# A change to a kernel

A Trainium2 kernel in raw Bass. Each change is traced through the code before it is run; then its result is given, and at the end why.

## The inputs

The reference program's inputs, by name, type and shape:

~~~text
x: float32 [4, 256, 256]
ctx_1024: float32 [4, 256, 128]
g_xattn: float32 [2]
g_ffn: float32 [2]
L0_xattn_Wq: float32 [128, 128]
L0_xattn_bq: float32 [128]
L0_xattn_Wk: float32 [128, 128]
L0_xattn_bk: float32 [128]
L0_ffn_gate_w: float32 [1408, 256]
L0_ffn_down_w: float32 [256, 704]
L0_ffn_gate_norm_w: float32 [256]
L0_ffn_down_norm_w: float32 [704]
L1_xattn_Wq: float32 [256, 2048]
L1_xattn_Wk: float32 [128, 2048]
L1_xattn_Wv: float32 [128, 2048]
L1_xattn_Wo: float32 [2048, 256]
L1_xattn_gq: float32 [128]
L1_xattn_gk: float32 [128]
L1_ffn_gate_w: float32 [64, 256]
L1_ffn_gu_w: float32 [64, 128, 256]
L1_ffn_dp_w: float32 [64, 256, 64]
L1_ffn_sh_gate_w: float32 [64, 256]
L1_ffn_sh_up_w: float32 [64, 256]
L1_ffn_sh_down_w: float32 [256, 64]
L1_ffn_sh_gate1_w: float32 [1, 256]
~~~

## The kernel

This version passes the check below. Parts that the changes do not touch are left out, as marked.

~~~python
from contextlib import ExitStack
import concourse.bass as bass
from concourse import mybir
F32 = mybir.dt.float32
F32R = mybir.dt.float32r
BF16 = mybir.dt.bfloat16
ALU = mybir.AluOpType
ACT = mybir.ActivationFunctionType
AX = mybir.AxisListType
P = 128
BATCH, SEQ, HID, CDIM = 4, 256, 256, 128
TOK = BATCH * SEQ
TILES = TOK // P
KH = HID // P
INTER = 704
HALF = INTER // 2
KI = 6
TAIL = INTER - 5 * P
HEADS, D = 16, 128
PAIRS = HEADS // 2
GROUPS = PAIRS * BATCH
EXPERTS, TOPK, EI = 64, 8, 64
EPAIRS = EXPERTS // 2
LOGC = 66
# ... lines 25 to 31 stand in the diff
    with ExitStack() as ctx:
        def sb(name, shape, dt=F32):
            return ctx.enter_context(nc.sbuf_tensor(name, shape, dt))
        def sem(name):
            return ctx.enter_context(nc.semaphore(name))
        bank = [ctx.enter_context(nc.psum_tensor(f"bank{i}", [P, 512], F32)) for i in range(8)]
# ... lines 38 to 40 left out
        ident = sb("ident", [P, P])
        ident_b = sb("ident_b", [P, P], BF16)
# ... lines 43 to 45 left out
        minus_magic = sb("minus_magic", [P, 1])
# ... lines 47 to 55 left out
        mv = sb("mv", [P, TILES, 2])
        vare = sb("vare", [P, TILES])
        rstd = sb("rstd", [P, TILES])
# ... lines 59 to 107 left out
        l_hvo, l_out = sem("l_hvo"), sem("l_out")
        l_exp = [sem(f"l_exp{i}") for i in range(4)]
        pool_const = sem("pool_const")
        v_const, g_ctx = sem("v_const"), sem("g_ctx")
        a_ctx, a_tg = sem("a_ctx"), sem("a_tg")
        v_link = sem("v_link")
        link_n = [0]
        def link(dve, ins):
            link_n[0] += 1
# ... lines 117 to 124 stand in the diff
        def sf(name, shape, dt=F32):
            return bctx.enter_context(nc.sbuf_tensor(name, shape, dt))
        ctxT_raw = sf("ctxT_raw", [P, TOK])
# ... lines 128 to 147 stand in the diff
        qkA = flat[:, 0:2 * TOK].rearrange("p (i n) -> p i n", i=2)
# ... lines 149 to 173 stand in the diff
        a_exp, a_Thi, a_rawQ, a_sqQ, a_rawK, a_hiQ, a_hiK, a_Ohi, a_Mhi, a_Whi = (sem(n) for n in (
            "a_exp", "a_Thi", "a_rawQ", "a_sqQ", "a_rawK", "a_hiQ", "a_hiK", "a_Ohi", "a_Mhi", "a_Whi"))
        v_max, v_shift_c, v_Tlo, v_Y, v_inv, v_Qlo, v_Klo, v_sqK, v_mk, v_mq, v_Olo, v_Mlo, v_gk = (
            sem(n) for n in ("v_max", "v_shift_c", "v_Tlo", "v_Y", "v_inv", "v_Qlo", "v_Klo", "v_sqK", "v_mk",
                             "v_mq", "v_Olo", "v_Mlo", "v_gk"))
        g_rk, g_rq, g_kn, g_att, g_Wlo = sem("g_rk"), sem("g_rq"), sem("g_kn"), sem("g_att"), sem("g_Wlo")
        dctx = ExitStack()
        def sd(name, shape, dt=F32):
            return dctx.enter_context(nc.sbuf_tensor(name, shape, dt))
        gate_s = sd("gate_s", [P, 2, 512])
        prod = sd("prod", [P, 2, 512])
        inter = sd("inter", [P, 2, 512])
        inter_hi, inter_lo = sd("inter_hi", [P, 2, 512], F32R), sd("inter_lo", [P, 2, 512], F32R)
        w_all = sd("w_all", [P, 4, 512])
        e_more = sd("e_more", [P, 768])
        s_hi, s_lo = sd("s_hi", [P, 2, KH, EI], F32R), sd("s_lo", [P, 2, KH, EI], F32R)
        sdn_hi, sdn_lo = sd("sdn_hi", [EI, HID], F32R), sd("sdn_lo", [EI, HID], F32R)
        xT_end = sd("xT_end", [P, KH, TOK])
        final = sd("final", [P, 2, 2, 512])
        dctx.close()
        t_log, v_log, v_shift, a_wexp, v_wt, t_xT, a_xT, g_rw, a_rw, g_Elo = (sem(n) for n in (
            "t_log", "v_log", "v_shift", "a_wexp", "v_wt", "t_xT", "a_xT", "g_rw", "a_rw", "g_Elo"))
        t_wk, a_wk, l_wrows = sem("t_wk"), sem("a_wk"), sem("l_wrows")
        l_wall = [sem(f"l_wall{i}") for i in range(4)]
        t_G, t_U, t_W, t_D, t_F, a_silu, a_Ihi, a_Ehi, v_mul1, v_mul2, v_Ilo, v_Elo, v_out = (sem(n) for n in (
# ... lines 199 to 202 left out
        SBK, TBK, OBK, YBK, QBK, KBK = [0, 1], [2, 3], 4, 5, 6, 7
# ... lines 204 to 220 left out
        def _(sp):
# ... lines 222 to 234 left out
            sp.dma_start(g2[:, :], norm_g2.partition_broadcast(P)).then_inc(l_g2, 16)
# ... lines 236 to 240 left out
            def load_qk(p):
                sp.wait_ge(g_Wlo, p - 1)
                sp.dma_start(raw[:, p % 2, :], head_qk[p]).then_inc(l_hqk[p % 2], 16)
# ... lines 244 to 255 stand in the diff
                sp.dma_start(e_raw(q), expert_w[q]).then_inc(l_exp[q], 16)
            def spread_rows(r, e, t):
                for h in range(2):
                    row = w_rows[bass.ds(e * 2 + h, 1), t * 512:(t + 1) * 512].rearrange("a n -> (a n)")
                    sp.dma_start(w_all[h * EI:(h + 1) * EI, r, :],
# ... lines 261 to 311 left out
        def _(pool):
# ... lines 313 to 319 left out
            def power(k, src, dst, n):
                pool.wait_ge(v_pow, k + 1)
                pool.tensor_tensor(dst, src, minus_half[:, 0:n], ALU.pow).then_inc(g_pow, 1)
            def low_w(p):
                pool.wait_ge(a_Whi, p + 1)
                pool.tensor_tensor(w_lo(p), raw[:, p % 2, :], f(w_hi(p)), ALU.subtract).then_inc(g_Wlo, 1)
# ... lines 326 to 334 left out
            pool.tensor_tensor(ctx_lo[:, :, :], ctx_raw[:, :, :], f(ctx_hi[:, :, :]), ALU.subtract).then_inc(g_ctx, 1)
            power(1, tinyB[:, 0, :], tinyB[:, 1, :], TILES)
            low_w(2)
            low_w(3)
            pool.wait_ge(l_g2, 16)
            for i in range(TILES):
                pool.wait_ge(v_h1, 2 * i + 2)
                pool.tensor_tensor(w2[:, i, :], h_raw[:, i % 2, :], g2[:, :], ALU.mult).then_inc(g_w2, 1)
# ... lines 343 to 349 stand in the diff
                pool.tensor_tensor(rk[:, :], msq[:, 4:8], minus_half[:, 0:4], ALU.pow).then_inc(g_rk, 1)
                pool.wait_ge(g_rk, n + 1)
                k = k_raw[:, n % 2, :, :, :].rearrange("p t h d -> p (t h) d")
                pool.tensor_tensor(k, k, rk[:, :].unsqueeze(2).broadcast_to([P, 4, D]),
                                   ALU.mult).then_inc(g_kn, 1)
# ... lines 355 to 358 left out
            def normalise_att(n, h):
                pool.wait_ge(v_inv, n * 2 + h + 1)
                a = att[:, n % 2, h, :, :]
# ... lines 362 to 373 stand in the diff
            for g in range(GROUPS):
                n = g + 4
                if n - 1 < GROUPS:
                    rms_k(n - 1)
                if g + 1 < GROUPS:
                    for h in range(2):
# ... lines 380 to 405 stand in the diff
                                          u[:, 2 * j + t, k * P:(k + 1) * P], ident[:, :])
                mm.then_inc(t_u, 1)
# ... lines 408 to 460 left out
            mix(3)
            pe.wait_ge(a_abs, 3)
# ... lines 463 to 474 stand in the diff
                pe.wait_ge(a_gw, 1)
                if i >= 1:
                    pe.wait_ge(a_s1, i)
                for c in range(4):
                    if c == 2 and i >= 1:
                        pe.wait_ge(v_h1, 2 * i)
                    for k in range(KH):
                        mm = pe.matmul(bank[c][:, 0:HALF], qT[:, i % 2, k, :],
                                       gate_t[:, k, c * HALF:(c + 1) * HALF], start=k == 0, stop=k == KH - 1)
# ... lines 484 to 514 stand in the diff
                return split_mm(pe, out, lhs_hi[:, c:c + P], lhs_lo[:, c:c + P], w_hi(p)[:, w0:w0 + 256],
                                w_lo(p)[:, w0:w0 + 256], k == 0, last)
            def proj_q(n, bk=QBK, fresh=False):
                b, p = n // PAIRS, n % PAIRS
                if b == 0:
                    pe.wait_ge(g_Wlo, p + 1)
                if p == 0:
                    pe.wait_ge(c_u, 5 + b)
# ... lines 523 to 530 left out
            def proj_k(n, bk=KBK, fresh=False):
                b, p = n // PAIRS, n % PAIRS
                if b == 0:
                    pe.wait_ge(g_Wlo, p + 1)
                if not fresh:
                    wait(pe, a_rawK, n)
                    wait(pe, v_Klo, n - 1)
                for t in range(2):
                    mm = project(bank4(bk)[:, t, :], ctxT_hi, ctxT_lo, (2 * b + t) * P, p, 512, 0, True)
                mm.then_inc(t_K, 1)
            def turn_q(n, bk=QBK):
                pe.wait_ge(a_rawQ, n + 1)
                for h in range(2):
                    for t in range(2):
                        mm = pe.transpose(bank4(bk)[:, h, t * P:(t + 1) * P], q_raw[:, n % 2, t, h, :],
                                          ident[:, :])
                mm.then_inc(t_TQ, 1)
            def turn_k(n, bk=KBK):
                pe.wait_ge(g_kn, n + 1)
                for h in range(2):
                    for t in range(2):
                        mm = pe.transpose(bank4(bk)[:, h, t * P:(t + 1) * P], k_raw[:, n % 2, t, h, :],
                                          ident[:, :])
                mm.then_inc(t_TK, 1)
            def scores(n):
# ... lines 556 to 595 left out
            def fuse_vo(p, bk=KBK):
                pe.wait_ge(l_hvo, p * 16 + 16)
                for h in range(2):
                    mm = pe.matmul(bank4(bk)[:, h, :], wvo_raw[:, h * P:(h + 1) * P],
                                   wvo_raw[:, 256 + h * 256:512 + h * 256], start=True, stop=True)
                mm.then_inc(t_M, 1)
# ... lines 602 to 626 left out
            def gate_mm(par, t, bk, part, done):
                for k in range(KH):
                    c = part * 256 + k * P
                    mm = split_mm(pe, bank[bk][:, :], e_hi[:, par, c:c + P], e_lo[:, par, c:c + P],
                                  xnT_hi[:, k, t * 512:(t + 1) * 512], xnT_lo[:, k, t * 512:(t + 1) * 512],
                                  k == 0, k == KH - 1)
                mm.then_inc(done, 1)
            def experts_down(par, slot, t, s, start=False):
                pe.wait_ge(v_Ilo, s + 1)
                for hb in range(2):
                    c = 512 + hb * P
# ... lines 638 to 682 stand in the diff
                    scores(g + 1)
                if g + 2 < GROUPS:
                    pe.wait_ge(a_sqQ, 4 * min(n, GROUPS))
                    turn_q(g + 2)
                pe.wait_ge(a_rawK, min(n, GROUPS))
# ... lines 688 to 801 left out
        def _(act):
            def copy_rows(first, j, bk):
                act.wait_ge(t_u, first * 4 + j + 1)
                dst = xnT_hi if first else xT
                act.activation(dst[:, :, j * 256:(j + 1) * 256], bank4(bk), ACT.Copy).then_inc(
                    a_u if first else c_u, 1)
# ... lines 808 to 810 left out
            for i in range(2):
                for h in range(2):
                    act.wait_ge(t_qkA, 2 * i + h + 1)
                    act.activation(qkA[:, i, h * 512:(h + 1) * 512], bank[2 * i + h][:, :], ACT.Identity,
                                   bias=bqk[:, i:i + 1]).then_inc(a_qkA, 1)
# ... lines 816 to 826 left out
            def split_w(p):
                act.wait_ge(l_hqk[p % 2], (p // 2) * 16 + 16)
                act.activation(w_hi(p), raw[:, p % 2, :], ACT.Copy).then_inc(a_Whi, 1)
# ... lines 830 to 854 left out
            act.activation(hs[0:TAIL, 0, 0:HID], down_raw[0:TAIL, 5, :], ACT.Abs,
                           accum_out=absum[0:TAIL, 2:3]).then_inc(a_abs, 1)
            act.wait_ge(l_ctx, 16)
            act.activation(ctx_hi[:, :, :], ctx_raw[:, :, :], ACT.Copy).then_inc(a_ctx, 1)
            act.wait_ge(pool_const, 5)
            act.wait_ge(v_gr, 1)
# ... lines 861 to 873 stand in the diff
                if i + 1 < TILES:
                    copy_q1(i + 1)
                act.wait_ge(t_y1, i + 1)
                if i >= 2:
                    act.wait_ge(v_h1, 2 * (i - 1))
# ... lines 879 to 881 left out
                ins.then_inc(a_s1, 1)
                if i >= 1:
                    act.wait_ge(v_h1, 2 * i)
                    act.activation(junk[:, :], h_raw[:, (i - 1) % 2, :], ACT.Square,
                                   accum_out=sumh[:, i - 1:i]).then_inc(a_h1, 1)
                    act.wait_ge(a_h1, i)
            act.wait_ge(v_dr, 1)
            act.activation(down_t[0:TAIL, 5, :], down_raw[0:TAIL, 5, :], ACT.Identity,
                           bias=minus_magic[0:TAIL, 0:1])
            act.activation(down_t[:, 0:5, :], down_raw[:, 0:5, :], ACT.Identity,
                           bias=minus_magic[:, 0:1]).then_inc(a_dw, 1)
# ... lines 893 to 903 stand in the diff
                act.activation(q_raw[:, n % 2, :, :, :].rearrange("p t h d -> p (t h d)"), bank[bk][:, :],
                               ACT.Copy).then_inc(a_rawQ, 1)
            def square_q(n, bk=QBK):
                act.wait_ge(a_rawQ, n + 1)
                wait(act, v_mq, n - 1)
                for c in range(4):
                    sq = bank[bk][:, c * D:(c + 1) * D]
                    act.activation(sq, sq, ACT.Square,
                                   accum_out=ssq[:, n % 2, c:c + 1]).then_inc(a_sqQ, 1)
            def raw_k(n, bk=KBK):
                act.wait_ge(t_K, n + 1)
                wait(act, t_TK, n - 1)
                act.activation(k_raw[:, n % 2, :, :, :].rearrange("p t h d -> p (t h d)"), bank[bk][:, :],
                               ACT.Copy).then_inc(a_rawK, 1)
            def high_q(n, bk=QBK):
                act.wait_ge(t_TQ, n + 1)
                wait(act, t_S, n * 2 - 2)
                act.activation(qh[:, :, n % 2, :], bank4(bk), ACT.Copy).then_inc(a_hiQ, 1)
            def high_k(n, bk=KBK):
                act.wait_ge(t_TK, n + 1)
                wait(act, t_S, n * 2 - 2)
                act.activation(kh[:, :, n % 2, :], bank4(bk), ACT.Copy, scale=gk[:, 0:1]).then_inc(a_hiK, 1)
            def exps(n, h):
                act.wait_ge(v_shift_c, n + 1)
                wait(act, t_T, n * 2 - 2)
                for t in range(2):
                    act.activation(att[:, n % 2, h, t, :], bank4(SBK[h])[:, t, :], ACT.Exp,
                                   bias=shift[:, n % 2, h, t:t + 1], scale=rq[:, n % 4, t * 2 + h:t * 2 + h + 1],
                                   accum_out=rowsum[:, n % 2, h, t:t + 1]).then_inc(a_exp, 1)
            def high_m(p, bk=KBK):
                act.wait_ge(t_M, p + 1)
                act.activation(m_hi[:, p, :, :], bank4(bk), ACT.Copy, scale=tg[:, 1:2]).then_inc(a_Mhi, 1)
# ... lines 936 to 943 left out
            def keep_shared(half, bk):
                act.wait_ge(t_wk, half * 2 + 2)
                act.activation(shT[:, half * 512:half * 512 + 512], bank[bk][0:2, :], ACT.Copy).then_inc(a_wk, 1)
            def split_e(q):
                act.wait_ge(l_exp[q % 4], (q // 4) * 16 + 16)
                act.activation(e_hi[:, q % 4, :], e_raw(q % 4), ACT.Copy).then_inc(a_Ehi, 1)
            def silu(slot, s, rows=P):
                act.wait_ge(t_G, s + 1)
                wait(act, v_mul1, s - 1)
                act.activation(gate_s[0:rows, slot, :], bank[GB][0:rows, :], ACT.Silu).then_inc(a_silu, 1)
# ... lines 954 to 996 stand in the diff
                    high_q(g + 2)
                if g + 1 < PAIRS:
                    high_m(g + 1)
                if g in (19, 20):
                    copy_rows(2, g - 19, KBK)
# ... lines 1002 to 1017 left out
                if n < GROUPS:
                    square_q(n)
# ... lines 1020 to 1022 left out
                wait(act, t_Y, g * 2)
# ... lines 1024 to 1031 stand in the diff
                if g == 23:
                    weight_exps(0)
# ... lines 1034 to 1094 left out
            silu(1, 2 * EPAIRS + 1, EI)
            act.wait_ge(t_D, 2 * EPAIRS - 1)
# ... lines 1097 to 1105 stand in the diff
                link(dve, ins)
                for i in range(i0, i1):
                    ins = dve.bn_aggr(mv[:, i, :], stats[:, i, :])
                link(dve, ins)
            def ask_rstd(i0, i1):
                dve.tensor_scalar(vare[:, i0:i1], mv[:, i0:i1, 1], EPS, None, ALU.add).then_inc(v_pow, 1)
            def normalise(i0, i1):
                for i in range(i0, i1):
                    dve.tensor_scalar(u[:, i, :], x[:, i, :], mv[:, i, 0:1], rstd[:, i:i + 1], ALU.subtract,
                                      ALU.mult).then_inc(v_u, 1)
            def low_rows(first, j, bk):
                dve.wait_ge(a_u, (first - 1) * 4 + j + 1)
                c = slice(j * 256, (j + 1) * 256)
                dve.tensor_tensor(xnT_lo[:, :, c], bank4(bk), f(xnT_hi[:, :, c]),
                                  ALU.subtract).then_inc(c_u, 1)
# ... lines 1121 to 1124 left out
            dve.tensor_copy(ident_b[:, :], ident[:, :]).then_inc(v_const, 1)
            dve.tensor_copy(ones_r[:, :], ones[:, 0:EI]).then_inc(v_const, 1)
            def max_A(b):
                dve.wait_ge(t_eA, b + 1)
# ... lines 1129 to 1135 stand in the diff
            normalise(4, TILES)
            def norm_A(b):
# ... lines 1138 to 1172 left out
            T = tinyB
            dve.tensor_scalar(T[:, 0, :], mv[:, :, 1], 1.0 + EPS, EPS * EPS, ALU.mult, ALU.add).then_inc(v_pow, 1)
            dve.wait_ge(l_g1, 16)
            for i in range(TILES):
                ins = dve.scalar_tensor_tensor(w1[:, i, :], x[:, i, :], mv[:, i, 0:1], g1[:, :], ALU.subtract,
# ... lines 1178 to 1196 stand in the diff
                dve.tensor_reduce(amax2[:, i:i + 1], w2[:, i, :], AX.X, ALU.max,
                                  apply_absolute_value=True).then_inc(v_amax, 1)
            def scale_up(i):
                dve.tensor_scalar(w2[:, i, :], w2[:, i, :], T[:, 2, i:i + 1], MAGIC, ALU.mult,
                                  ALU.add).then_inc(v_r2, 1)
            def ask_rms2(i0, i1):
                dve.wait_ge(a_h1, i1)
                dve.tensor_scalar(T[:, 5, i0:i1], sumh[:, i0:i1], 1.0 / INTER, EPS, ALU.mult, ALU.add).then_inc(v_pow, 1)
# ... lines 1205 to 1211 stand in the diff
                link(dve, dve.scalar_tensor_tensor(T[:, 2, c], T[:, 7, c], 127.0, T[:, 6, c], ALU.mult, ALU.mult))
                link(dve, dve.tensor_scalar(T[:, 5, c], T[:, 3, c], 1.0 / 127.0, wsc[:, 1:2], ALU.mult, ALU.mult))
                link(dve, dve.tensor_scalar(T[:, 7, c], T[:, 5, c], tg[:, 2:3], None, ALU.mult))
            for i in range(TILES):
# ... lines 1216 to 1222 left out
                dve.wait_ge(t_z1, i + 1)
                if i >= 2:
                    dve.wait_ge(a_h1, i - 1)
                    dve.wait_ge(g_w2, i - 1)
                for c in range(2):
                    cs = slice(c * HALF, (c + 1) * HALF)
                    dve.scalar_tensor_tensor(h_raw[:, i % 2, cs], bank[2 + c][:, 0:HALF], T[:, 4, i:i + 1],
                                             silu_g[:, i % 2, cs], ALU.mult, ALU.mult).then_inc(v_h1, 1)
# ... lines 1231 to 1241 stand in the diff
            dve.tensor_scalar(gk[:, :], gqk_raw[:, 0:1], gqk_raw[:, 1:2], float(D) ** -0.5, ALU.mult,
# ... lines 1243 to 1272 stand in the diff
                                  ALU.subtract).then_inc(v_Qlo, 1)
            def low_k(n, bk=KBK):
                dve.wait_ge(a_hiK, n + 1)
                dve.scalar_tensor_tensor(kl[:, :, n % 2, :], bank4(bk), gk[:, 0:1], f(kh[:, :, n % 2, :]), ALU.mult,
                                         ALU.subtract).then_inc(v_Klo, 1)
            def mean_k(n):
                dve.wait_ge(a_rawK, n + 1)
# ... lines 1280 to 1293 left out
            def row_max(n, h):
                dve.wait_ge(t_S, n * 2 + h + 1)
                wait(dve, a_exp, n * 4 - 4)
                dve.tensor_reduce(rowmax[:, n % 2, h, :], bank4(SBK[h]), AX.X, ALU.max,
                                  negate=True).then_inc(v_max, 1)
            def row_shift(n):
                dve.wait_ge(v_max, n * 2 + 2)
                dve.wait_ge(g_rq, n + 1)
                dve.tensor_tensor(shift[:, n % 2, :, :], rowmax[:, n % 2, :, :],
                                  rq[:, n % 4, :].rearrange("p (t h) -> p h t", t=2), ALU.mult).then_inc(v_shift_c, 1)
# ... lines 1304 to 1317 left out
            def low_m(p, bk=KBK):
                dve.wait_ge(a_Mhi, p + 1)
                dve.scalar_tensor_tensor(m_lo[:, p, :, :], bank4(bk), tg[:, 1:2], f(m_hi[:, p, :, :]), ALU.mult,
                                         ALU.subtract).then_inc(v_Mlo, 1)
# ... lines 1322 to 1360 left out
            def times_shared(slot, s, t):
# ... lines 1362 to 1364 left out
                dve.tensor_tensor(inter[0:EI, slot, :], prod[0:EI, slot, :], bank[2][0:EI, :],
                                  ALU.mult).then_inc(v_mul2, 1)
            def times_loaded(slot, s, par, turn):
# ... lines 1368 to 1370 left out
                dve.tensor_tensor(inter[:, slot, :], prod[:, slot, :], w_all[:, par, :], ALU.mult).then_inc(v_mul2, 1)
            def low_inter(slot, s, rows=P):
# ... lines 1373 to 1400 stand in the diff
                    row_max(g + 1, 0)
                if g:
                    low_o(g - 1)
                if g + 1 < GROUPS:
                    row_max(g + 1, 1)
# ... lines 1406 to 1425 left out
                if g % PAIRS == 0 and g:
                    add_output(g // PAIRS - 1)
                if g == 17:
                    dve.wait_ge(v_Y, 2)
# ... lines 1430 to 1436 stand in the diff
                if g == 24:
                    weights(0)
# ... lines 1439 to 1460 left out
            def finish(t):
                for hb in range(2):
                    dve.wait_ge(t_F, 2 * t + hb + 1)
                    dve.scalar_tensor_tensor(final[:, hb, t, :], bank[ACC[hb][t]][:, :], tg[:, 3:4],
                                             xT_end[:, hb, t * 512:(t + 1) * 512], ALU.mult, ALU.add).then_inc(v_out, 1)
            for q in range(2, 16):
                step(q, q % 2, q, q + 2, q // 4)
                if q == 2:
                    tile_stats(4, 6)
                if q == 3:
# ... lines 1471 to 1477 stand in the diff
                if q in (6, 7):
                    low_rows(2, q - 4, TBK[q - 6])
# ... lines 1480 to 1558 left out
~~~

## The check

Each version is built for the chip and then run in the instruction-level simulator with its race detector on. The run must end, and the outputs must be finite and agree with the reference within bounds. A version can fail by a data race, a semaphore race, a deadlock, NaN or inf, wrong values, a read of memory that it has not written, or a refusal by the build. The simulator fills memory that was never written with NaN and refuses most reads of bytes that still belong to an earlier tile.

## Change 1, to the kernel above

~~~diff
--- before.py
+++ after.py
@@ -25,7 +25,7 @@
 EPS = 1e-5
 MAGIC = 12582912.0
 LOWEST = -3.0e38
-EARLY = 4
+EARLY = 5
 def flamingo_kernel(nc, x_tok, ctx_tok, ctxT, qk0, bias0, gains, gate_wT, down_wT, down_tail,
                     norm_g1, norm_g2, gqk, head_qk, head_vo, router_w, expert_w, shared_w,
                     shared_down, outT, w_rows):
@@ -117,8 +117,7 @@
             ins.then_inc(v_link, 1)
             dve.wait_ge(v_link, link_n[0])
         v_pow, g_pow = sem("v_pow"), sem("g_pow")
-        pow_n = [0]
-        v_u, t_u, a_u, c_u = sem("v_u"), sem("t_u"), sem("a_u"), sem("c_u")
+        v_u, g_u, t_u, a_u, c_u = sem("v_u"), sem("g_u"), sem("t_u"), sem("a_u"), sem("c_u")
         t_qkA, a_qkA, t_eA, v_mA, a_eA, v_nA, t_aA, a_aA, t_oA, v_xA = (sem(n) for n in (
             "t_qkA", "a_qkA", "t_eA", "v_mA", "a_eA", "v_nA", "t_aA", "a_aA", "t_oA", "v_xA"))
         bctx = ExitStack()
@@ -128,20 +127,18 @@
         ctx_raw = sf("ctx_raw", [P, TILES, CDIM])
         wqk0 = sf("wqk0", [P, 2, D])
         g1 = sf("g1", [P, HID])
-        g2 = sf("g2", [P, INTER])
         xT = sf("xT", [P, KH, TOK])
         gate_raw = sf("gate_raw", [P, KH, 2 * INTER])
+        w1 = sf("w1", [P, TILES, HID])
+        qT = sf("qT", [P, 2, KH, P], BF16)
+        gate_t = sf("gate_t", [P, KH, 2 * INTER], BF16)
+        g2 = sf("g2", [P, INTER])
+        hs = sf("hs", [P, 4, INTER])
         down_raw = sf("down_raw", [P, KI, HID])
-        gate_t = sf("gate_t", [P, KH, 2 * INTER], BF16)
+        junk = sf("junk", [P, INTER])
+        w2 = sf("w2", [P, TILES, INTER])
+        hT = sf("hT", [P, 2, KI, P], BF16)
         down_t = sf("down_t", [P, KI, HID], BF16)
-        w1 = sf("w1", [P, TILES, HID])
-        q1 = sf("q1", [P, TILES, HID], BF16)
-        qT = sf("qT", [P, 2, KH, P], BF16)
-        hs = sf("hs", [P, 4, INTER])
-        w2 = sf("w2", [P, TILES, INTER])
-        q2 = sf("q2", [P, 2, INTER], BF16)
-        hT = sf("hT", [P, 2, KI, P], BF16)
-        junk = sf("junk", [P, INTER])
         bctx.close()
         silu_g, h_raw = hs[:, 0:2, :], hs[:, 2:4, :]
         flat = w2[:, :, :].rearrange("p i n -> p (i n)")
@@ -149,25 +146,25 @@
         attA = flat[:, 2 * TOK:4 * TOK].rearrange("p (b m n) -> p b m n", b=BATCH, m=2)
         attT_A = flat[:, 4 * TOK:5 * TOK].rearrange("p (s j n) -> p s j n", s=2, j=2)
         a_abs, t_abs, a_gw, a_dw = sem("a_abs"), sem("t_abs"), sem("a_gw"), sem("a_dw")
-        v_q1, t_q1, a_q1, t_y1, t_z1, a_s1, v_h1, a_h1 = (sem(n) for n in (
-            "v_q1", "t_q1", "a_q1", "t_y1", "t_z1", "a_s1", "v_h1", "a_h1"))
-        v_r2, a_r2, t_q2, a_q2, t_y2, v_xB = (sem(n) for n in ("v_r2", "a_r2", "t_q2", "a_q2", "t_y2", "v_xB"))
+        t_q1, a_q1, t_y1, t_z1, a_s1, v_h1, a_h1 = (sem(n) for n in (
+            "t_q1", "a_q1", "t_y1", "t_z1", "a_s1", "v_h1", "a_h1"))
+        v_r2, t_q2, a_q2, t_y2, v_xB = (sem(n) for n in ("v_r2", "t_q2", "a_q2", "t_y2", "v_xB"))
         v_gr, v_dr, v_r1, v_amax, g_w2, v_abs = (sem(n) for n in ("v_gr", "v_dr", "v_r1", "v_amax", "g_w2", "v_abs"))
         cctx = ExitStack()
         def sc(name, shape, dt=F32):
             return cctx.enter_context(nc.sbuf_tensor(name, shape, dt))
-        back_hi = sc("back_hi", [P, PAIRS - EARLY, 768], F32R)
-        back_lo = sc("back_lo", [P, PAIRS - EARLY, 768], F32R)
-        m_hi, m_lo = sc("m_hi", [P, PAIRS, 2, HID], F32R), sc("m_lo", [P, PAIRS, 2, HID], F32R)
-        qh, ql = sc("qh", [P, 2, 2, SEQ], F32R), sc("ql", [P, 2, 2, SEQ], F32R)
-        kh, kl = sc("kh", [P, 2, 2, SEQ], F32R), sc("kl", [P, 2, 2, SEQ], F32R)
         q_raw = sc("q_raw", [P, 2, 2, 2, D])
         k_raw = sc("k_raw", [P, 2, 2, 2, D])
         k_sq = sc("k_sq", [P, 2, 2, D])
+        qh, ql = sc("qh", [P, 2, 2, SEQ], F32R), sc("ql", [P, 2, 2, SEQ], F32R)
+        kh, kl = sc("kh", [P, 2, 2, SEQ], F32R), sc("kl", [P, 2, 2, SEQ], F32R)
         att = sc("att", [P, 2, 2, 2, SEQ])
+        m_hi, m_lo = sc("m_hi", [P, PAIRS, 2, HID], F32R), sc("m_lo", [P, PAIRS, 2, HID], F32R)
         attT_hi = sc("attT_hi", [P, 2, 2, SEQ], F32R)
         attT_lo = sc("attT_lo", [P, 2, 2, SEQ], F32R)
         o_hi, o_lo = sc("o_hi", [P, 2, SEQ], F32R), sc("o_lo", [P, 2, SEQ], F32R)
+        back_hi = sc("back_hi", [P, PAIRS - EARLY, 768], F32R)
+        back_lo = sc("back_lo", [P, PAIRS - EARLY, 768], F32R)
         cctx.close()
         t_S, t_T, t_O, t_Y, t_Q, t_K, t_TQ, t_TK, t_M = (sem(n) for n in (
             "t_S", "t_T", "t_O", "t_Y", "t_Q", "t_K", "t_TQ", "t_TK", "t_M"))
@@ -244,12 +241,11 @@
             def load_vo(p):
                 sp.wait_ge(t_M, p)
                 sp.dma_start(wvo_raw[:, :], head_vo[p]).then_inc(l_hvo, 16)
-            for p in range(2, EARLY + 2):
+            for p in range(2, PAIRS - 1):
                 load_qk(p)
-            for p in range(1, EARLY - 1):
-                load_vo(p)
-                load_qk(p + EARLY + 1)
-            for p in range(EARLY - 1, PAIRS):
+            load_vo(1)
+            load_qk(PAIRS - 1)
+            for p in range(2, PAIRS):
                 load_vo(p)
             for q in range(2):
                 sp.wait_ge(g_Wlo, PAIRS - 1 + q)
@@ -343,7 +339,11 @@
                 if i == 4:
                     power(2, tinyB[:, 5, 0:4], tinyB[:, 6, 0:4], 4)
             power(3, tinyB[:, 5, 4:8], tinyB[:, 6, 4:8], 4)
-            power(4, vare[:, 0:2], rstd[:, 0:2], 2)
+            def normalise(i0, k):
+                pool.wait_ge(g_pow, k + 1)
+                for i in range(i0, i0 + 2):
+                    pool.tensor_scalar(u[:, i, :], x[:, i, :], mv[:, i, 0:1], rstd[:, i:i + 1], ALU.subtract,
+                                       ALU.mult).then_inc(g_u, 1)
             def rms_k(n):
                 pool.wait_ge(v_mk, n + 1)
                 wait(pool, g_kn, n)
@@ -362,12 +362,19 @@
                 pool.tensor_tensor(a, a, rowinv[:, n % 2, h, :].unsqueeze(2).broadcast_to([P, 2, SEQ]),
                                    ALU.mult).then_inc(g_att, 1)
             rms_k(0)
+            rms_k(1)
+            power(4, vare[:, 0:2], rstd[:, 0:2], 2)
+            normalise(0, 4)
             low_w(EARLY)
-            power(5, vare[:, 2:8], rstd[:, 2:8], 6)
-            rms_k(1)
+            power(5, vare[:, 2:4], rstd[:, 2:4], 2)
+            normalise(2, 5)
             rms_q(0)
             rms_k(2)
+            power(6, vare[:, 4:6], rstd[:, 4:6], 2)
+            normalise(4, 6)
             rms_q(1)
+            power(7, vare[:, 6:8], rstd[:, 6:8], 2)
+            normalise(6, 7)
             normalise_att(0, 0)
             normalise_att(0, 1)
             rms_q(2)
@@ -380,26 +387,26 @@
                         normalise_att(g + 1, h)
                 if n - 1 < GROUPS:
                     rms_q(n - 1)
-                if g + EARLY + 1 < PAIRS:
-                    low_w(g + EARLY + 1)
+                if g + EARLY < PAIRS:
+                    low_w(g + EARLY)
                 if g == 9:
                     pool.wait_ge(a_rw, 1)
                     pool.tensor_tensor(r_lo[:, :, :], r_raw[:, :, :], f(r_hi[:, :, :]), ALU.subtract).then_inc(g_rw, 1)
                 if g == 17:
-                    power(6, vare[:, 0:4], rstd[:, 0:4], 4)
+                    power(8, vare[:, 0:4], rstd[:, 0:4], 4)
                 if g in (27, 28):
                     q = g - 27
                     pool.wait_ge(a_Ehi, q + 1)
                     pool.tensor_tensor(e_lo[:, q, :], e_raw(q), f(e_hi[:, q, :]),
                                        ALU.subtract).then_inc(g_Elo, 1)
-            power(7, vare[:, 4:8], rstd[:, 4:8], 4)
+            power(9, vare[:, 4:8], rstd[:, 4:8], 4)
             pool.wait_ge(a_rw, 3)
             pool.tensor_tensor(s_lo[:, :, :, :], s_raw[:, :, :, :], f(s_hi[:, :, :, :]), ALU.subtract).then_inc(g_rw, 1)
             pool.tensor_tensor(sdn_lo[:, :], sdn_raw[:, :], f(sdn_hi[:, :]), ALU.subtract).then_inc(g_rw, 1)
         @block.tensor
         def _(pe):
             def turn_rows(first, j, bk):
-                pe.wait_ge(v_u, first * 8 + 2 * j + 2)
+                pe.wait_ge(*((v_u, 2 * j + 2), (g_u, 2 * j + 2), (v_u, 8 + 2 * j + 2))[first])
                 for k in range(KH):
                     for t in range(2):
                         mm = pe.transpose(bank4(bk)[:, k, t * P:(t + 1) * P],
@@ -463,12 +470,12 @@
             pe.wait_ge(v_xA, 4)
             sum_abs([(P, 1), (TAIL, 2)], 1)
             def turn_q1(i):
-                pe.wait_ge(v_q1, i + 1)
+                pe.wait_ge(v_r1, i + 1)
                 if i >= 2:
                     pe.wait_ge(a_q1, i - 1)
-                bk = bank[4 + i % 2][:, :].bitcast(BF16)
                 for k in range(KH):
-                    mm = pe.transpose(bk[:, k * P:(k + 1) * P], q1[:, i, k * P:(k + 1) * P], ident_b[:, :])
+                    mm = pe.transpose(bank[4 + i % 2][:, k * P:(k + 1) * P], w1[:, i, k * P:(k + 1) * P],
+                                      ident[:, :])
                 mm.then_inc(t_q1, 1)
             def gate_up(i):
                 pe.wait_ge(a_q1, i + 1)
@@ -484,31 +491,29 @@
                     if c == 1:
                         mm.then_inc(t_y1, 1)
                 mm.then_inc(t_z1, 1)
-            pe.wait_ge(v_const, 2)
             turn_q1(0)
             for i in range(TILES):
                 if i + 1 < TILES:
                     turn_q1(i + 1)
                 gate_up(i)
             def turn_q2(i):
-                pe.wait_ge(a_r2, i + 1)
-                if i >= 2:
-                    pe.wait_ge(a_q2, i - 1)
-                bk = bank[6 + i % 2][:, :].bitcast(BF16)
-                for k in range(KI):
-                    n = P if k < 5 else TAIL
-                    mm = pe.transpose(bk[0:n, k * P:(k + 1) * P], q2[:, i % 2, k * P:k * P + n], ident_b[:, :])
-                mm.then_inc(t_q2, 1)
-            def down(i):
-                pe.wait_ge(a_q2, i + 1)
-                pe.wait_ge(a_dw, 1)
+                pe.wait_ge(v_r2, i + 1)
                 if i >= 2:
                     pe.wait_ge(v_xB, i - 1)
                 else:
                     pe.wait_ge(a_q1, TILES)
                 for k in range(KI):
                     n = P if k < 5 else TAIL
-                    mm = pe.matmul(bank[4 + i % 2][:, 0:HID], hT[0:n, i % 2, k, :], down_t[0:n, k, :],
+                    bk, c = (4, k) if k < 4 else (2, k - 4)
+                    mm = pe.transpose(bank[bk + i % 2][0:n, c * P:(c + 1) * P], w2[:, i, k * P:k * P + n],
+                                      ident[:, :])
+                mm.then_inc(t_q2, 1)
+            def down(i):
+                pe.wait_ge(a_q2, i + 1)
+                pe.wait_ge(a_dw, 1)
+                for k in range(KI):
+                    n = P if k < 5 else TAIL
+                    mm = pe.matmul(bank[2 + i % 2][:, HID:2 * HID], hT[0:n, i % 2, k, :], down_t[0:n, k, :],
                                    start=k == 0, stop=k == KI - 1)
                 mm.then_inc(t_y2, 1)
             def project(out, lhs_hi, lhs_lo, c, p, w0, k, last):
@@ -638,45 +643,53 @@
                     mm = split_mm(pe, bank[ACC[hb][t]][:, :], e_hi[:, par, c:c + P], e_lo[:, par, c:c + P],
                                   inter_hi[:, slot, :], inter_lo[:, slot, :], start, False)
                 mm.then_inc(t_D, 1)
+            pe.wait_ge(g_ctx, 1)
+            pe.wait_ge(v_abs, 2)
+            proj_k(0, 7, True)
+            proj_k(1, 6, True)
+            pe.wait_ge(a_s1, TILES)
+            fuse_vo(0, 1)
             turn_q2(0)
-            for i in range(TILES):
-                if i + 1 < TILES:
-                    turn_q2(i + 1)
-                down(i)
-                if i == 4:
-                    pe.wait_ge(g_ctx, 1)
-                    proj_k(0, 0, True)
-                if i == 5:
-                    proj_k(1, 1, True)
-                if i == 6:
-                    turn_rows(1, 0, 2)
-            fuse_vo(0, 3)
-            pe.wait_ge(a_q2, TILES - 1)
-            proj_q(0, 6, True)
-            turn_k(0, 2)
+            turn_q2(1)
+            proj_k(2, 0, True)
+            down(0)
+            turn_k(0, 7)
+            down(1)
+            turn_q2(2)
+            turn_k(1, 6)
+            down(2)
+            turn_q2(3)
+            pe.wait_ge(v_Mlo, 1)
+            turn_rows(1, 0, 1)
+            down(3)
+            turn_q2(4)
+            pe.wait_ge(a_rawK, 3)
+            proj_q(0, 0, True)
+            pe.wait_ge(v_Klo, 1)
+            proj_q(1, 7, True)
+            down(4)
+            proj_k(3, 1, True)
+            turn_q2(5)
+            pe.wait_ge(a_sqQ, 4)
+            turn_q(0, 0)
+            pe.wait_ge(v_Klo, 2)
+            proj_q(2, 6, True)
+            down(5)
+            turn_q2(6)
+            pe.wait_ge(a_sqQ, 8)
+            turn_q(1, 7)
+            down(6)
+            turn_q2(7)
+            pe.wait_ge(a_rawK, 4)
+            scores(0)
+            pe.wait_ge(v_Qlo, 2)
+            proj_q(3, 7, True)
+            down(7)
+            pe.wait_ge(a_q2, TILES)
+            turn_rows(1, 1, 4)
+            turn_rows(1, 2, 5)
             pe.wait_ge(v_xB, TILES)
-            proj_k(2, 5, True)
-            proj_q(1, 4, True)
-            pe.wait_ge(v_Mlo, 1)
-            turn_k(1, 3)
-            pe.wait_ge(a_sqQ, 4)
-            turn_q(0, 6)
-            pe.wait_ge(a_q2, TILES)
-            proj_k(3, 7, True)
-            pe.wait_ge(a_rawK, 1)
-            proj_q(2, 0, True)
-            pe.wait_ge(v_Qlo, 1)
-            turn_q(1, 6)
-            pe.wait_ge(a_rawK, 2)
-            proj_q(3, 1, True)
-            pe.wait_ge(v_Klo, 1)
-            turn_rows(1, 1, 2)
-            pe.wait_ge(a_sqQ, 16)
-            scores(0)
-            pe.wait_ge(v_Klo, 2)
-            turn_rows(1, 2, 3)
-            pe.wait_ge(a_rawK, 3)
-            turn_rows(1, 3, 5)
+            turn_rows(1, 3, 2)
             for g in range(GROUPS):
                 n = g + 4
                 if g + 1 < GROUPS:
@@ -861,13 +874,14 @@
             act.activation(gate_t[:, :, :], gate_raw[:, :, :], ACT.Identity, bias=minus_magic[:, 0:1]).then_inc(a_gw, 1)
             split_w(2)
             split_w(3)
+            split_w(4)
             act.activation(spare[:, :], tg[:, 0:1], ACT.Silu)
             def copy_q1(i):
                 act.wait_ge(t_q1, i + 1)
                 if i >= 2:
                     act.wait_ge(t_z1, i - 1)
                 act.activation(qT[:, i % 2, :, :].rearrange("p k n -> p (k n)"),
-                               bank[4 + i % 2][:, :].bitcast(BF16)[:, 0:HID], ACT.Copy).then_inc(a_q1, 1)
+                               bank[4 + i % 2][:, 0:HID], ACT.Identity, bias=minus_magic[:, 0:1]).then_inc(a_q1, 1)
             act.wait_ge(a_abs, 3)
             copy_q1(0)
             for i in range(TILES):
@@ -893,11 +907,14 @@
             act.wait_ge(v_h1, 2 * TILES)
             act.activation(junk[:, :], h_raw[:, 1, :], ACT.Square,
                            accum_out=sumh[:, TILES - 1:TILES]).then_inc(a_h1, 1)
-            def round_q2(i):
-                act.wait_ge(v_r2, i + 1)
+            def copy_q2(i):
+                act.wait_ge(t_q2, i + 1)
                 if i >= 2:
-                    act.wait_ge(t_q2, i - 1)
-                act.activation(q2[:, i % 2, :], w2[:, i, :], ACT.Identity, bias=minus_magic[:, 0:1]).then_inc(a_r2, 1)
+                    act.wait_ge(t_y2, i - 1)
+                act.activation(hT[:, i % 2, 0:4, :].rearrange("p k n -> p (k n)"), bank[4 + i % 2][:, :],
+                               ACT.Identity, bias=minus_magic[:, 0:1])
+                act.activation(hT[:, i % 2, 4:6, :].rearrange("p k n -> p (k n)"), bank[2 + i % 2][:, 0:2 * P],
+                               ACT.Identity, bias=minus_magic[:, 0:1]).then_inc(a_q2, 1)
             def raw_q(n, bk=QBK):
                 act.wait_ge(t_Q, n + 1)
                 wait(act, t_TQ, n - 1)
@@ -954,43 +971,39 @@
             def high_inter(slot, s, rows=P):
                 act.wait_ge(v_mul2, s + 1)
                 act.activation(inter_hi[0:rows, slot, :], inter[0:rows, slot, :], ACT.Copy).then_inc(a_Ihi, 1)
-            round_q2(0)
-            for i in range(TILES):
-                if i + 1 < TILES:
-                    round_q2(i + 1)
-                act.wait_ge(t_q2, i + 1)
-                if i >= 2:
-                    act.wait_ge(t_y2, i - 1)
-                bk = bank[6 + i % 2][:, :].bitcast(BF16)
-                act.activation(hT[:, i % 2, 0:5, :].rearrange("p k n -> p (k n)"), bk[:, 0:5 * P], ACT.Copy)
-                act.activation(hT[0:TAIL, i % 2, 5, :], bk[0:TAIL, 5 * P:6 * P], ACT.Copy).then_inc(a_q2, 1)
-                if i == 6:
-                    raw_k(0, 0)
-            raw_k(1, 1)
-            split_w(EARLY)
             act.activation(spare[:, :], tg[:, 0:1], ACT.Exp)
-            copy_rows(1, 0, 2)
-            high_m(0, 3)
-            raw_q(0, 6)
-            square_q(0, 6)
-            raw_k(2, 5)
-            raw_q(1, 4)
+            raw_k(0, 7)
+            copy_q2(0)
+            raw_k(1, 6)
+            copy_q2(1)
+            high_m(0, 1)
             act.wait_ge(v_gk, 1)
-            high_k(0, 2)
-            square_q(1, 4)
-            high_q(0, 6)
-            raw_k(3, 7)
-            raw_q(2, 0)
-            high_k(1, 3)
-            square_q(2, 0)
-            high_q(1, 6)
-            raw_q(3, 1)
-            square_q(3, 1)
-            copy_rows(1, 1, 2)
+            high_k(0, 7)
+            copy_q2(2)
+            raw_k(2, 0)
+            high_k(1, 6)
+            copy_rows(1, 0, 1)
+            copy_q2(3)
+            raw_q(0, 0)
+            square_q(0, 0)
+            copy_q2(4)
+            raw_k(3, 1)
+            raw_q(1, 7)
+            square_q(1, 7)
+            high_q(0, 0)
+            copy_q2(5)
+            raw_q(2, 6)
+            copy_q2(6)
+            high_q(1, 7)
+            square_q(2, 6)
+            copy_q2(7)
             for h in range(2):
                 exps(0, h)
-            copy_rows(1, 2, 3)
-            copy_rows(1, 3, 5)
+            raw_q(3, 7)
+            square_q(3, 7)
+            copy_rows(1, 1, 4)
+            copy_rows(1, 2, 5)
+            copy_rows(1, 3, 2)
             for g in range(GROUPS):
                 n = g + 4
                 if g + 2 < GROUPS:
@@ -1024,8 +1037,8 @@
                 act.activation(o_hi[:, :, :], bank4(OBK), ACT.Copy).then_inc(a_Ohi, 1)
                 if n < GROUPS:
                     raw_k(n)
-                if g + EARLY + 1 < PAIRS:
-                    split_w(g + EARLY + 1)
+                if g + EARLY < PAIRS:
+                    split_w(g + EARLY)
                 if g == 8:
                     act.wait_ge(l_router, 16)
                     act.activation(r_hi[:, :, :], r_raw[:, :, :], ACT.Copy).then_inc(a_rw, 1)
@@ -1097,9 +1110,8 @@
             high_inter(1, 2 * EPAIRS + 1, EI)
         @block.vector
         def _(dve):
-            def ask_pow():
-                pow_n[0] += 1
-                dve.wait_ge(g_pow, pow_n[0])
+            def ask_pow(k):
+                dve.wait_ge(g_pow, k + 1)
             def tile_stats(i0, i1):
                 for i in range(i0, i1):
                     ins = dve.bn_stats(stats[:, i, :], x[:, i, :])
@@ -1129,7 +1141,7 @@
                 dve.tensor_reduce(nmA[:, b, :], bank4(b), AX.X, ALU.max, negate=True).then_inc(v_mA, 1)
             max_A(0)
             max_A(1)
-            ask_pow()
+            ask_pow(0)
             normalise(0, 4)
             max_A(2)
             max_A(3)
@@ -1178,19 +1190,15 @@
                                                ALU.mult)
             link(dve, ins)
             link(dve, dve.tensor_reduce(T[:, 3, :], w1[:, :, :], AX.X, ALU.max, apply_absolute_value=True))
-            ask_pow()
+            ask_pow(1)
             link(dve, dve.tensor_tensor(T[:, 5, :], T[:, 3, :], T[:, 1, :], ALU.mult))
             link(dve, dve.tensor_scalar(T[:, 6, :], T[:, 5, :], EPS, None, ALU.max))
             link(dve, dve.reciprocal(T[:, 7, :], T[:, 6, :]))
             link(dve, dve.scalar_tensor_tensor(T[:, 3, :], T[:, 7, :], 127.0, T[:, 1, :], ALU.mult, ALU.mult))
             dve.tensor_scalar(T[:, 4, :], T[:, 6, :], 1.0 / 127.0, wsc[:, 0:1], ALU.mult, ALU.mult)
-            for i in range(TILES + 1):
-                if i < TILES:
-                    dve.tensor_scalar(w1[:, i, :], w1[:, i, :], T[:, 3, i:i + 1], MAGIC, ALU.mult,
-                                      ALU.add).then_inc(v_r1, 1)
-                if i:
-                    dve.wait_ge(v_r1, i)
-                    dve.tensor_scalar(q1[:, i - 1, :], w1[:, i - 1, :], MAGIC, None, ALU.subtract).then_inc(v_q1, 1)
+            for i in range(TILES):
+                dve.tensor_scalar(w1[:, i, :], w1[:, i, :], T[:, 3, i:i + 1], MAGIC, ALU.mult,
+                                  ALU.add).then_inc(v_r1, 1)
             weight_scale(1, INTER * HID)
             def absmax(i):
                 dve.wait_ge(g_w2, i + 1)
@@ -1205,7 +1213,7 @@
             def scales2(i0, i1):
                 c = slice(i0, i1)
                 dve.wait_ge(v_amax, i1)
-                ask_pow()
+                ask_pow(2 + i0 // 4)
                 link(dve, dve.tensor_tensor(T[:, 2, c], T[:, 6, c], amax2[:, c], ALU.mult))
                 link(dve, dve.tensor_scalar(T[:, 3, c], T[:, 2, c], EPS, None, ALU.max))
                 link(dve, dve.reciprocal(T[:, 7, c], T[:, 3, c]))
@@ -1231,11 +1239,11 @@
                 if i == TILES - 1:
                     scales2(0, 4)
                     scale_up(0)
+                    scale_up(1)
                 if i:
                     absmax(i - 1)
                 if i == 4:
                     ask_rms2(0, 4)
-            scale_up(1)
             absmax(TILES - 1)
             ask_rms2(4, 8)
             dve.wait_ge(l_gqk, 16)
@@ -1243,30 +1251,14 @@
                               ALU.mult).then_inc(v_gk, 1)
             def add_down(i):
                 dve.wait_ge(t_y2, i + 1)
-                dve.scalar_tensor_tensor(x[:, i, :], bank[4 + i % 2][:, 0:HID], T[:, 7, i:i + 1], x[:, i, :],
+                dve.scalar_tensor_tensor(x[:, i, :], bank[2 + i % 2][:, HID:2 * HID], T[:, 7, i:i + 1], x[:, i, :],
                                          ALU.mult, ALU.add).then_inc(v_xB, 1)
-            for i in range(TILES + 2):
-                if i == 2:
-                    scales2(4, 8)
-                if i + 2 < TILES:
-                    scale_up(i + 2)
-                if i >= 2:
-                    add_down(i - 2)
-                if i == 4:
-                    dve.wait_ge(v_xB, 2)
-                    tile_stats(0, 2)
-                    ask_rstd(0, 2)
-                if i == 6:
-                    ask_pow()
-                    normalise(0, 2)
-                    dve.wait_ge(v_xB, 4)
-                    tile_stats(2, 4)
-                if i == 8:
-                    dve.wait_ge(v_xB, 6)
-                    tile_stats(4, 6)
-            dve.wait_ge(v_xB, TILES)
-            tile_stats(6, TILES)
-            ask_rstd(2, TILES)
+            def add_stats(j):
+                add_down(2 * j)
+                add_down(2 * j + 1)
+                dve.wait_ge(v_xB, 2 * j + 2)
+                tile_stats(2 * j, 2 * j + 2)
+                ask_rstd(2 * j, 2 * j + 2)
             def low_q(n, bk=QBK):
                 dve.wait_ge(a_hiQ, n + 1)
                 dve.tensor_tensor(ql[:, :, n % 2, :], bank4(bk), f(qh[:, :, n % 2, :]),
@@ -1373,28 +1365,37 @@
                 dve.wait_ge(a_Ihi, s + 1)
                 dve.tensor_tensor(inter_lo[0:rows, slot, :], inter[0:rows, slot, :], f(inter_hi[0:rows, slot, :]),
                                   ALU.subtract).then_inc(v_Ilo, 1)
-            low_rows(1, 0, 2)
-            low_m(0, 3)
+            scale_up(2)
             mean_k(0)
+            scale_up(3)
+            add_stats(0)
             mean_k(1)
-            ask_pow()
-            normalise(2, TILES)
+            scales2(4, 8)
+            scale_up(4)
+            low_m(0, 1)
+            low_k(0, 7)
+            scale_up(5)
+            add_stats(1)
+            low_k(1, 6)
+            low_rows(1, 0, 1)
+            scale_up(6)
+            mean_k(2)
             mean_q(0)
-            mean_k(2)
-            low_k(0, 2)
+            scale_up(7)
+            low_q(0, 0)
             mean_q(1)
-            low_q(0, 6)
-            low_k(1, 3)
+            add_stats(2)
+            low_q(1, 7)
+            row_max(0, 0)
+            row_max(0, 1)
+            row_shift(0)
+            add_stats(3)
             mean_q(2)
-            low_q(1, 6)
-            for h in range(2):
-                row_max(0, h)
-            row_shift(0)
-            low_rows(1, 1, 2)
             for h in range(2):
                 row_inverse(0, h)
-            low_rows(1, 2, 3)
-            low_rows(1, 3, 5)
+            low_rows(1, 1, 4)
+            low_rows(1, 2, 5)
+            low_rows(1, 3, 2)
             for g in range(GROUPS):
                 n = g + 4
                 if g + 1 < GROUPS:
@@ -1430,7 +1431,7 @@
                     tile_stats(0, 4)
                     ask_rstd(0, 4)
                 if g == 18:
-                    ask_pow()
+                    ask_pow(8)
                     normalise(0, 4)
                 if g == 21:
                     choose(0)
@@ -1471,7 +1472,7 @@
                     tile_stats(6, TILES)
                     ask_rstd(4, TILES)
                 if q == 4:
-                    ask_pow()
+                    ask_pow(9)
                     normalise(4, 6)
                 if q == 5:
                     normalise(6, TILES)
~~~

### Trace

1. Hunks in order.
 - `EARLY = 4` becomes 5. It drives `back_hi`/`back_lo` and the loop bounds of `low_w` and `split_w`.
 - `pow_n` goes; semaphore `g_u` is added.
 - The first scratch set is reordered, without `q1` and `q2`. `v_q1`, `a_r2` go. The second set (`q_raw` ... `back_lo`) is reordered over it.
 - SP: the `load_qk`/`load_vo` order changes.
 - Pool: a new `normalise` writes `u` and increments `g_u`. The power calls become 4 to 9. The order of `rms_k`, `rms_q` and `low_w` changes.
 - PE: `turn_rows` waits on `g_u`. `turn_q1` transposes fp32 `w1`. `turn_q2` transposes `w2` into banks 4/5 and 2/3. `down` writes the upper half of bank 2/3. The lead-in is reordered.
 - ACT: `split_w(4)` comes early. `copy_q1` and `copy_q2` subtract MAGIC. The lead-in is reordered and `split_w(EARLY)` there is removed. The loop calls `split_w(g + EARLY)`.
 - DVE: `ask_pow(k)` is explicit, `q1` rounding goes, `add_down` reads the new bank half, `add_stats` is added and the lead-in is reordered.

2. Space. The second set was 79872 + 2·4·3072 = 104448 bytes per partition and is now 79872 + 2·3·3072 = 98304. The first set is now 96256. The storage of `w_hi(p)` for p < EARLY is declared in lines left out. If it holds EARLY slots of 768 fp32 twice, it grows by 6144, which equals what the second set gives up. Nothing printed exceeds the old peak.

3. Does the overlay destroy live data early on? `k_raw` at 4096 to 8192 covers `ctx_raw`. `raw_k(0)` follows `t_K`, and PE issued `proj_k(0)` after `pe.wait_ge(v_abs, 2)`, which DVE gives behind `ask_pow(1)`; Pool's `power(1)` comes after its read of `ctx_raw`, so Pool's read is over. `m_hi[0]` at 34816 to 36864 covers `w1` tiles 5 and 6. `high_m(0)` follows `t_M`, whose matmul PE issues after every `turn_q1`; the skill's TensorE page says matmuls complete in program order. `m_lo[0]` at 51200 to 53248 covers `silu_g` slot 1 and the start of `h_raw` slot 0. Before `low_m(0, 1)`, DVE passes `g_w2` 8 and `a_h1` 8; Pool gives `g_w2` 8 only after `v_h1` 16, so DVE's own reads of `silu_g` are over too. Closed.

4. Bank reuse in the down path. `turn_q2(0)` writes banks 4 and 2. `pe.wait_ge(a_q1, TILES)` covers bank 4. For bank 2, `v_r2` 1 comes from `scale_up(0)`, queued on DVE behind the tile 7 `h_raw` operations and the `link` waits inside `scales2(0, 4)`. For i = 2, `pe.wait_ge(v_xB, 1)` covers the DVE read of bank 2; `down(0)` had already waited for `a_q2` 1, so the ACT reads are done. For i = 7 the wait is `v_xB` 6, tile 5 in bank 3. Closed.

5. Unwritten PSUM in `copy_q2`? It reads 128 partitions of bank 2/3 columns 0 to 255, while k = 5 writes only TAIL = 64 partitions. The rest holds finite `gate_up` output (columns 0 to 351, all partitions), and `down` reads `hT[0:n]`. Harmless.

6. Power numbering. `ask_rstd` in `add_stats(0..3)` supplies the fifth to eighth `v_pow` increments, matching powers 4 to 7. The later pair match 8 and 9, as do `ask_pow(8)` and `ask_pow(9)`. Closed.

7. Who splits which weight? Printed ACT calls are `split_w(2)`, `split_w(3)`, the new `split_w(4)`, then `split_w(g + EARLY)` in the loop: p = 5 at g = 0, 6 at g = 1, 7 at g = 2. Pairs 0 and 1 are presumably in the lines left out, as each pair needs one. So `a_Whi` is 5 when ACT enters its loop. On the load side, `split_w(4)` needs `l_hqk[0]` at 48, the third load of that slot, and `load_qk(4)` waits for `g_Wlo` 3, reached by `low_w(2)`. Fine.

8. Pool's matching calls are `low_w(2)`, `low_w(3)`, then the context line `low_w(EARLY)` in the lead-in, then `low_w(g + EARLY)` in the loop. With EARLY = 4 the lead-in line was pair 4 and the loop began at `g + EARLY + 1` = 5. Now the lead-in line is pair 5, the loop begins with pair 5 again, and no printed call handles pair 4. Is this only redundant?

9. `low_w(5)` executes `pool.wait_ge(a_Whi, 6)`. By step 7 the sixth increment is `split_w(5)` in ACT's loop at g = 0. ACT gets there only after its lead-in, which contains `copy_rows(1, 1, 4)`: `act.wait_ge(t_u, first * 4 + j + 1)`, value 6.

10. `t_u` 6 comes from PE's `turn_rows(1, 1, 4)`, whose wait is `(g_u, 2 * j + 2)` = `g_u` 4. `g_u` is incremented only by Pool's `normalise`: two by `normalise(0, 4)` before `low_w(EARLY)`, the next two by `normalise(2, 5)` after it. Pool's queue is in order, so with Pool held at `low_w(5)`, `g_u` stays at 2.

11. Could another increment break the ring? The ring is Pool `low_w(5)`, ACT `split_w(5)`, ACT `copy_rows(1, 1, 4)`, PE `turn_rows(1, 1, 4)`, Pool `normalise(2, 5)`, which stands behind `low_w(5)`. A spare `a_Whi` increment would need one more split ahead of the loop, and the diff removes exactly that one: the lead-in `split_w(EARLY)` is deleted and `split_w(4)` takes its place. In the old code `low_w(4)` waited for `a_Whi` 5, given by the lead-in split without needing any later Pool work. Even earlier in ACT's lead-in, `exps(0, h)` needs `v_shift_c`, which `row_shift(0)` gives only after `g_rq` 1; `rms_q(0)` also stands behind `low_w(5)`. The ring closes on every schedule.

12. Does anything fail before the stop? Bank 7 goes from `raw_k(0, 7)` through `mean_k(0)`, `rms_k(0)` and `g_kn` 1 to `turn_k(0, 7)`. `proj_q(1, 7)` waits for `v_Klo` 1. Bank 1 passes from `high_m`/`low_m` to `turn_rows(1, 0, 1)` by `v_Mlo` 1, and `proj_k(3, 1)` follows the `c_u` 5 wait in `proj_q(0)`. The unwritten low half of pair 4 would matter only later, since `proj_q(4)` and `proj_k(4)` lie in the main loop.

13. Weighing: the certain fault is the wait of `low_w(EARLY)` on a split that lies behind work Pool has yet to do. The missing `low_w(4)` ranks second and is never reached. The forecast is a stop with Pool, ACT and PE waiting on each other, DVE behind them.

Verdict before the run: it deadlocks (chance of passing: 3 in 100).

### Result

The version deadlocked.

~~~text
DeadlockException: Deadlock detected!
simulate(): machine quiescent with 33 timeline(s) still parked — deadlock:
  core 0 I-1392: parked on SemWait { wait: SyncWait { sync_type: semaphore, id: 161, ant_name: Some("v_xB"), wait_mode: sem_ge_imm, wait_value: Some(5), wait_reg: None }, receive_overhead_ns: 29 }
  core 0 I-5120: parked on SemWait { wait: SyncWait { sync_type: semaphore, id: 158, ant_name: Some("t_q2"), wait_mode: sem_ge_imm, wait_value: Some(7), wait_reg: None }, receive_overhead_ns: 4 }
  core 0 I-571: parked on SemWait { wait: SyncWait { sync_type: semaphore, id: 186, ant_name: Some("a_Whi"), wait_mode: sem_ge_imm, wait_value: Some(6), wait_reg: None }, receive_overhead_ns: 35 }
[cut]
~~~

## Trying a fix

Steps 8 to 11 found it. Pool's `low_w(EARLY)` is the parked wait on `a_Whi` for 6, with `g_Wlo` still 4. The `t_q2` 7 wait is ACT's `copy_q2(6)`; the `v_xB` 5 wait is PE's `turn_q2(6)`, an earlier stop than the trace named. The message is cut.

~~~diff
--- before.py
+++ after.py
@@ -366,5 +366,5 @@
             power(4, vare[:, 0:2], rstd[:, 0:2], 2)
             normalise(0, 4)
-            low_w(EARLY)
+            low_w(EARLY - 1)
             power(5, vare[:, 2:4], rstd[:, 2:4], 2)
             normalise(2, 5)
~~~

`low_w(4)` needs `a_Whi` 5, which `split_w(4)` gives before the ACT lead-in, so `power(5)`, `normalise(2, 5)` and `rms_q(0)` can run. Each pair from 4 to 7 is then split once in order, and `g_Wlo` 5 releases `load_qk(6)` and `load_vo(1)` behind it. No space or count changes. The remaining risk is a hazard in the reordered lead-in or in the left-out bodies that the stop hid. Chance of passing: 85 in 100.

The patched version failed with a data race.

~~~text
RaceCondition: Single-core race (core 0)
WRITE(w_all) without proper synchronization with prior op READ(kh) which is PE instruction #2203, but this WRITE is only synchronized with PE instructions through #2191. The current op is SDMA packets on HWDGE queue of SP (qSPDynamicHW) engines 0,1,2,3,4,5,6,7,8,9,10,11,12,13,14,15 (#35 on engine 0).
Prior Instruction I-3934 :  PE Matmult out=[dt.float32@bank1_set+256:[[512, 128], [1, 256]]] in=[dt.float32r@kh_set+768:[[1024, 128], [1, 256]], dt.float32r@ql_set+896:[[1024, 128], [1, 128]]] start_tensor_calc=False stop_tensor_calc=True tile_size=(128, 128) tile_position=(0, 0)  update:S[t_S]++1
[cut]
~~~

### A second try, on top of the first

The deadlock is gone; a race that it hid now shows. An SDMA write of `w_all`, ordered after PE only through #2191, meets the `kh` read of #2203. From the common base, `w_all` is bytes 20480 to 28672. Before the change `back_lo`, `m_hi[0]` and `m_hi[1]` lay there. The reordered second set puts `kh` (18432 to 22528), `kl` and `att` there, read until the last groups. `e_more` and the `s_` tensors fall on `att` too. The waits, likely written for the old neighbours, must again guard them. A wait on `t_S` would leave `att` open, so placement is mended: 18432 bytes of padding give `e_more` to `final` their old offsets from `m_hi`; 27648 more put `w_all` at 90112 to 98304, inside `back_lo`. The message is cut.

~~~diff
--- before.py
+++ after.py
@@ -182,5 +182,5 @@
         inter = sd("inter", [P, 2, 512])
         inter_hi, inter_lo = sd("inter_hi", [P, 2, 512], F32R), sd("inter_lo", [P, 2, 512], F32R)
-        w_all = sd("w_all", [P, 4, 512])
+        sd("gap_att", [P, 4608])
         e_more = sd("e_more", [P, 768])
         s_hi, s_lo = sd("s_hi", [P, 2, KH, EI], F32R), sd("s_lo", [P, 2, KH, EI], F32R)
@@ -188,4 +188,6 @@
         xT_end = sd("xT_end", [P, KH, TOK])
         final = sd("final", [P, 2, 2, 512])
+        sd("gap_o", [P, 6912])
+        w_all = sd("w_all", [P, 4, 512])
         dctx.close()
         t_log, v_log, v_shift, a_wexp, v_wt, t_xT, a_xT, g_rw, a_rw, g_Elo = (sem(n) for n in (
~~~

The third set ends at 98304 bytes, exactly the second set's size, so the peak stays. `w_all` now follows `back_lo` readers, as its first two rows did before; `e_more` to `final` overlie the same parts of `m_hi` and `m_lo` as before. The risk is `gate_s` to `inter_lo`, which still cover `q_raw` to part of `kh`; expert steps likely start after the last scores. Left-out waits for rows 2 and 3 are a smaller risk. Chance of passing: 77 in 100.

The patched version passed the check.

The pass confirms that with both patches no deadlock or race remains in the simulator; it was not run on a chip. The patch cures both faults, adds no waits and gives up no part of the change. That `w_all` and `e_more` meet only finished readers rested on left-out waits, a guess that the check bears out. The same holds for `gate_s` to `inter_lo`, which still lie over `q_raw` to part of `kh`. The placing of `e_more` to `final` was not tested apart from that of `w_all`, so its need is not proven.

## Why change 1 failed

The rule comes from the code: Pool's queue is in order, so a wait in `low_w(p)` holds everything behind it, and the matching split has to stand ahead of any work that needs Pool's later instructions. In the first kernel EARLY was 4 and the lead-in contained `split_w(EARLY)`, so the same Pool line was safe. A chip would hang too: the Trainium skill's "Debugging Trainium Hangs" names unsatisfiable semaphore waits as a cause (not run).

The second fault has its own rule: tensors of sets opened after each other from one base share bytes, and any write into a later set, by a DMA or by an engine, must be ordered after the last use of the earlier tensor on those bytes. Before the change `w_all` lay over `back_lo` and the first pairs of `m_hi`, which are done with earlier than `kh`. Moving the second set without the third took that protection away.

The trace in hindsight. Steps 8 to 11 decided the first fault, and they hold. The dependence of step 11 through `copy_rows(1, 1, 4)` is real, but the run stopped sooner, in front of `exps(0, h)`. DVE's own stop is not shown; likely it was `mean_q(1)`, behind `rms_q(0)`, but the lines of `mean_q` are left out. Step 7 guessed that pairs 0 and 1 are split in lines left out; Pool got past `low_w(3)`, which needs one increment more than the three printed splits ahead of the loop give, and that agrees with it.

The missing `low_w(4)` of step 8 was never reached, and the patched version calls it. Step 2's storage for `w_hi(p)` rested on left-out lines. Steps 2 and 3 compared only the first and second sets. The third set was left unchecked, and the run after the first try showed that its old place failed for `w_all`; for `e_more` and the `s_` tensors no run shows it. The forecast named the right first stop and missed the race behind it.

To carry over. When a constant that names an index is changed and one engine's calls are rewritten around it, list every index on both the producing and the consuming engine, and check that the increment for each in-order wait does not depend on anything that the waiting engine does only behind that wait. When one set of overlaid tensors is reordered, recount what every later set on the same bytes now covers.
